# A change to a kernel

A Trainium2 kernel in raw Bass. Each change is traced through the code before it is run; then its result is given, and at the end why.

## The inputs

From the reference program:

~~~python
kernel_name = 'mk_flamingo_gated_d2_seqx_r4_202a75'
~~~

The reference program's inputs, by name, type and shape:

~~~text
x: float32 [4, 512, 256]
ctx_1024: float32 [4, 512, 256]
g_xattn: float32 [2]
g_ffn: float32 [2]
L0_xattn_Wq: float32 [256, 256]
L0_xattn_Wk: float32 [256, 256]
L0_xattn_Wv: float32 [256, 256]
L0_xattn_Wo: float32 [256, 256]
L0_ffn_w1s: float32 [256, 1024]
L0_ffn_w2s: float32 [256, 1024]
L0_ffn_w3s: float32 [1024, 256]
L0_ffn_W1: float32 [8, 256, 1024]
L0_ffn_W2: float32 [8, 256, 1024]
L0_ffn_W3: float32 [8, 1024, 256]
L0_ffn_Wg: float32 [256, 8]
L1_xattn_Wk: float32 [256, 256]
L1_xattn_Wv: float32 [256, 256]
L1_xattn_bv: float32 [256]
L1_xattn_Wq: float32 [256, 256]
L1_xattn_bq: float32 [256]
L1_xattn_Wo: float32 [256, 256]
L1_xattn_bo: float32 [256]
L1_ffn_W_exp: float32 [256, 1024]
L1_ffn_b_exp: float32 [1024]
L1_ffn_up_weights: float32 [10, 512, 2, 2]
L1_ffn_up_bias: float32 [1024]
L1_ffn_down_weights: float32 [10, 512, 2, 2]
L1_ffn_W_con: float32 [1024, 256]
L1_ffn_b_con: float32 [256]
L1_ffn_down_bias: float32 [256]
~~~

## The kernel

This version passes the check below. Parts that the changes do not touch are left out, as marked.

~~~python
from contextlib import ExitStack
import numpy as np
import concourse.bass as bass
from concourse import mybir
F32 = mybir.dt.float32
F32R = mybir.dt.float32r
I32 = mybir.dt.int32
U32 = mybir.dt.uint32
ALU = mybir.AluOpType
ACT = mybir.ActivationFunctionType
AX = mybir.AxisListType
P = 128
B, L, D = 4, 512, 256
T = B * L // P
TB = L // P
KD = D // P
NH = 16
DK = D // NH
F = 1024
KF = F // P
NE = 8
NT = T + NE - 1
# ... lines 23 to 26 left out
UNITS = T // 2
# ... lines 28 to 33 left out
def build(nc, x, ctxT, gates, wq0, wkv0, wo0, wg, wexp, wk1, wv1, wq1, wo1, bo1,
          weT, uplow, dnlow, high, cols, wc, bc, db, out):
    with ExitStack() as ctx:
# ... lines 37 to 40 left out
        def f32r(v):
            t = v.tensor
            if t.name not in twins:
                twins[t.name] = nc.alloc_sbuf_tensor_at(t.name + "_r", list(t.shape), F32R, offset=start[t.name])
            return bass.AP(tensor=twins[t.name], offset=v.offset, ap=[list(a) for a in v.ap])
# ... lines 46 to 50 left out
        ys = nc.dram_tensor("expert_rows", (NT * P, D), F32).ap()
# ... lines 52 to 54 left out
        WQ0 = sb("WQ0", [P, KD, D])
# ... lines 56 to 68 left out
        IDENT = sb("IDENT", [P, P])
# ... lines 70 to 72 left out
        GATE = sb("GATE", [P, 4])
        TG = sb("TG", [P, 4])
        IOTA8 = sb("IOTA8", [P, NE])
        IOTAM = sb("IOTAM", [P, T])
        IOTAT = sb("IOTAT", [1, NT])
        IOTAI = sb("IOTAI", [P, NE + T + NT], I32)
        IOTAX = sb("IOTAX", [P, P + 1 + NT + 1 + T], I32)
        IOTAF = sb("IOTAF", [P, P + 1 + NT + 1 + T])
        ROWNUM = IOTAF[:, 0:P]
        PARTNUM = IOTAF[:, P:P + 1]
        TILETOP = IOTAF[:, P + 1:P + 2 + NT]
        TILENUM = IOTAF[:, P + 2 + NT:P + 2 + NT + T]
        PRODQ = sb("PRODQ", [P, DK * DK * NH])
        PRODV = sb("PRODV", [P, DK * DK * NH])
        SHARED = sb("SHARED", [P, 2 * F])
        CTX = SHARED[:, 0:2 * KD * P].rearrange("p (r k t) -> p r k t", r=2, k=KD)
        PR = SHARED[:, 2 * KD * P:2 * KD * P + 2 * D].rearrange("p (r d) -> p r d", r=2)
        KV = SHARED[:, 2 * KD * P + 2 * D:2 * F].rearrange("p (r d) -> p r d", r=2)
        XN = sb("XN", [P, D])
        XH = sb("XH", [P, 2, D])
        XT = sb("XT", [P, KD, P])
# ... lines 94 to 113 left out
        INV = sb("INV", [P, NT], U32)
        SUMI = sb("SUMI", [P, NT])
        EI = sb("EI", [1, NT])
        GE = sb("GE", [1, NT, NE])
        SUM2 = sb("SUM2", [1, SLOTS, NT])
        TAB = sb("TAB", [1, 1 + SLOTS, NT], I32)
# ... lines 120 to 124 left out
        HB = SHARED[:, :].rearrange("p (r f) -> p r f", r=2)
# ... lines 126 to 138 left out
        PLACE = x2[:, after_rt:after_rt + T * 2 * NT].rearrange("p (t n) -> p t n", t=T)
        after_place = after_rt + T * 2 * NT
        TOPS = x2[:, after_place:after_place + T * (NT + 1)].rearrange("p (t n) -> p t n", t=T)
        HERE = flatV[:, KF * D:KF * D + T * P].rearrange("p (t m) -> p t m", t=T)
        TMPZ = EB[:, 1, :].rearrange("p (a d) -> p a d", a=4)
        WET = sb("WET", [P, KF, W1P])
        CTXB = [WET[:, :, :].rearrange("p c d -> p (c d)")[:, r * KD * L:(r + 1) * KD * L]
# ... lines 146 to 148 left out
        TMP = TMPH[:, :, :].rearrange("p a b -> p (a b)")
        BH = sb("BH", [P, KF])
        sf = SLOT[:, :, :].rearrange("p s w -> p (s w)")
        at = [0]
        def part(n):
            at[0] += n
            return sf[:, at[0] - n:at[0]]
# ... lines 156 to 162 stand in the diff
        H4 = part(KF * U).rearrange("p (c t) -> p c t", c=KF)
        TO = part(D)
        TY = part(D)
        CTXL1 = part(KD * L).rearrange("p (k t) -> p k t", k=KD)
        YG = part(TB * D).rearrange("p (t d) -> p t d", t=TB)
# ... lines 168 to 174 stand in the diff
        WVO = [WV1[:, k, :] for k in range(KD)]
        WVOL = [WO1[:, k, :] for k in range(KD)]
        BVB = HA[:, 0:KD, :]
        BVO = BIAS[:, 0, :]
        WEFFL = [G[:, :], HA[:, :, :].rearrange("p k t -> p (k t)")]
        MDNL = x2[:, 0:KF * D].rearrange("p (c d) -> p c d", c=KF)
        HF = [v.rearrange("p r d -> p (r d)") for v in (XS[:, :, :], XST[:, :, :, :].rearrange("p r k t -> p r (k t)"))]
# ... lines 182 to 186 left out
        STC = sb("STC", [P, TB, 6])
        MVC = sb("MVC", [P, TB, 2])
        VE = sb("VE", [P, TB])
        RS = sb("RS", [P, TB])
        BCD = sb("BCD", [P, D])
        PB = [ctx.enter_context(nc.psum_tensor(f"bank{i}", [P, 512], F32)) for i in range(8)]
        SCP = PB[0][:, 0:D]
        AOP = PB[0][:, D:2 * D]
        w_in = sem("w_in")
        wg_in = sem("wg_in")
# ... lines 197 to 207 left out
        tanh_s = sem("tanh_s")
        names = """qk_prod scores rowmax shifted exp_done sums a_ready av_read ln1_stats ln1_agg ln1_eps
        ln1_rstd xn_ready ln2_stats ln2_agg ln2_eps ln2_rstd xn2_ready x1_ready xT_done xT_sb q_done
# ... lines 211 to 222 left out
        slot_uses = sem("slot_uses")
# ... lines 224 to 239 left out
        ctx_split = sem("ctx_split")
# ... lines 241 to 244 left out
        ctx_in = [sem("ctx_in0"), sem("ctx_in1")]
# ... lines 246 to 250 left out
        d_xT_sb v_high q_high ctx_high fold_high sc_done nmax nmax_s p_done pT_done pT_hi pT_sb av_done rinv av_out x3_ready
# ... lines 252 to 254 left out
        ring_free = [sem(f"ring_free{i}") for i in range(3)]
# ... lines 256 to 279 left out
        def sweep_b(step):
            for t in range(NT + 2):
                step(lambda n: ((t - n) // 2, (t - n) % 2) if 0 <= t - n < NT else None)
        def num(jp):
            return 2 * jp[0] + jp[1]
        def tile(n):
            return n // 2, n % 2
# ... lines 287 to 299 stand in the diff
                if u and u < UNITS:
                    uses.append(("down", u - 1, 0))
            return {use: n for n, use in enumerate(uses)}
        RING = [PB[n] for n in (4, 6, 7)]
        RING_AT = ring_order()
        def ring(*use):
            n = RING_AT[use]
# ... lines 307 to 310 left out
            return bank[:, :].rearrange("p (q k t) -> p q k t", q=2, k=KD)
        def high_pair(n, bit, q):
            c0 = ((q >> bit) << (bit + 1)) | (q & ((1 << bit) - 1))
            cf = [HIC[:, n, bit, q, i:i + 1] for i in range(4)]
            if n:
                cf[1], cf[2] = cf[2], cf[1]
            return c0, c0 | (1 << bit), cf
# ... lines 318 to 324 stand in the diff
                t = 2 * j + par
                if not (isinstance(j, int) and j == 0):
                    sp.wait_ge(tile_in[par], 32 * j)
                    sp.wait_ge(s["kv_done"], t - 1)
                sp.dma_start(X[:, t, :], x[bass.ds(t * P, P), :]).then_inc(tile_in[par], 16)
                sp.dma_start(CTX[:, par, :, :],
# ... lines 331 to 333 left out
            for w, src in ((WQ0, wq0), (WKV0, wkv0)):
                sp.dma_start(w[:, :, :], src.rearrange("(k p) n -> p k n", p=P)).then_inc(w_in, 16)
            load_tile(0, 1)
            for w, src in ((WO0, wo0), (WG, wg)):
                sp.dma_start(w[:, :, :], src.rearrange("(k p) n -> p k n", p=P)).then_inc(wg_in, 16)
            sp.dma_start(GATE[:, :], gates.partition_broadcast(P)).then_inc(wg_in, 16)
# ... lines 340 to 371 left out
            for n in range(SLOTS, NE):
                base = sp.value_load(BASEI[0:1, n - 2:n - 1], min_val=1, max_val=NT + 1)
                sp.wait_ge(slot_uses, base)
                sp.dma_start(SLOT[:, n % SLOTS, :], wexp[n]).then_inc(slot_in[n % SLOTS], 16)
            sp.wait_ge(rt_ps, KF)
            def load_ctx(b):
                if b >= 2:
                    sp.wait_ge(c["sc_done"], TB * (b - 1))
                sp.dma_start(CTXB[b % 2], ctxT[:, b * L:(b + 1) * L].rearrange("(k p) t -> p k t", p=P))\
                    .then_inc(ctx_in[b % 2], 16)
            def outputs(b):
                for q in range(TB):
                    tile = b * TB + q
# ... lines 385 to 395 left out
        def _(gp):
            gp.memset(IDENT[:, :], 0.0).then_inc(consts, 1)
# ... lines 398 to 401 left out
            gp.affine_select(out=IDENT[:, :], in_=IDENT[:, :], compare_op=ALU.not_equal, fill=1.0,
# ... lines 403 to 408 left out
            gp.iota(IOTAI[:, NE + T:], pattern=[[1, NT]], base=0, channel_multiplier=0).then_inc(iotas, 1)
            gp.iota(IOTAX[:, 0:P], pattern=[[1, P]], base=0, channel_multiplier=0).then_inc(iotas, 1)
            gp.iota(IOTAX[:, P:P + 1], pattern=[[0, 1]], base=0, channel_multiplier=1).then_inc(iotas, 1)
            gp.iota(IOTAX[:, P + 1:P + 2 + NT], pattern=[[P, NT + 1]], base=0, channel_multiplier=0).then_inc(iotas, 1)
            gp.iota(IOTAX[:, P + 2 + NT:], pattern=[[1, T]], base=0, channel_multiplier=0).then_inc(iotas, 1)
# ... lines 414 to 443 left out
            def step(of):
                if (t3 := of(3)) is not None:
                    second_root(num(t3))
                if (t0 := of(0)) is not None:
# ... lines 448 to 450 left out
                    if first(t0, 1):
                        grown_up()
                    elif first(t0, 2):
                        value_bias()
                if (t1 := of(1)) is not None:
# ... lines 456 to 458 left out
                    for hf in range(2):
                        if not first(t1, 1):
# ... lines 461 to 493 left out
            def high(n, m, width, stage, at):
                for q in range(4):
# ... lines 496 to 502 left out
                    if at + q < NT:
# ... lines 504 to 527 left out
            gp.wait_ge(ys_out, 16 * NT)
            def gather(u):
                if u >= 2:
                    gp.wait_ge(x2_added, u - 1)
                for q in range(2):
                    t = 2 * u + q
                    gp.indirect_dma_start(out=YG[:, t % TB, :], out_offset=None, in_=ys,
# ... lines 535 to 545 left out
            for u in range(UNITS):
                if u + 2 < UNITS:
                    gather(u + 2)
                if u + 2 < UNITS:
# ... lines 550 to 552 left out
        def _(pe):
            def product(dst, lhs, rhs, chunks, signal=None):
                for k in range(chunks):
                    last = pe.matmul(dst, lhs(k), rhs(k), start=(k == 0), stop=(k == chunks - 1))
                if signal is not None:
                    last.then_inc(signal, 1)
            def flip(bank, src, signal, n=KD):
                for k in range(n):
                    last = pe.transpose(bank[:, k * P:(k + 1) * P], src[:, k * P:(k + 1) * P], IDENT[:, :])
                last.then_inc(signal, 1)
            pe.nop().then_inc(slot_uses, 1)
# ... lines 564 to 567 left out
            def up_half(t3, hf):
                n = 2 * num(t3) + hf
                for bank, w, done, free in ((PB[6], W1, "h1_done", "gelu_done"),
                                            (PB[7], W2, "h2_done", "mult_done")):
                    if not (first(t3, 1) and hf == 0):
                        pe.wait_ge(s[free], n)
                    for q in range(4):
                        m = 4 * hf + q
                        product(bank[:, q * P:(q + 1) * P], lambda k: w[:, k, m * P:(m + 1) * P],
                                lambda k: X2T[:, t3[1], k, :], KD, s[done] if q == 3 else None)
            def attended(t3):
                n3 = num(t3)
                pe.wait_ge(s["a_ready"], n3 + 1)
                if first(t3, 1):
                    pe.wait_ge(wg_in, 48)
# ... lines 583 to 585 left out
                flip(PB[3], AO[:, :], s["aT_done"])
            def out_rows(t3):
                n3 = num(t3)
                pe.wait_ge(s["aT_sb"], n3 + 1)
                if not first(t3, 1):
                    pe.wait_ge(s["lg_sb"], n3)
                product(PB[5][:, 0:D], lambda k: AT[:, k, :], lambda k: WO0[:, k, :], KD, s["o_done"])
            def down_rows(t4):
                n4 = num(t4)
                pe.wait_ge(s["mult_done"], 2 * n4 + 2)
                if not first(t4, 1):
                    pe.wait_ge(s["y_added"], n4)
                product(PB[2][:, 0:D], lambda k: HA[:, k, :], lambda k: W3[:, k, :], KF, s["y_done"])
            def normal_rows(t3):
                pe.wait_ge(s["xn2_ready"], num(t3) + 1)
                flip(PB[3], XH[:, t3[1], :], s["x2T_done"])
            def gate(t3):
                pe.wait_ge(s["x2T_sb"], num(t3) + 1)
                product(PB[5][:, 0:NE], lambda k: X2T[:, t3[1], k, :], lambda k: WG[:, k, :], KD, s["gate_done"])
            def step(of):
                t0, t3, t4 = of(0), of(3), of(4)
                if t3 is not None:
                    attended(t3)
# ... lines 609 to 620 stand in the diff
                    if first(t0, 2) and not first(t0, 1):
                        pair_products()
                if t4 is not None:
# ... lines 624 to 643 stand in the diff
                    for m in range(KD):
                        product(bank[:, m * D:(m + 1) * D], lambda k: a[:, k, m * P:(m + 1) * P], lambda k: b[:, k, :],
                                KD, pair_ps if m == KD - 1 else None)
                for m in range(KD):
                    product(PB[2][:, m:m + 1], lambda k: WK1[:, k, m * P:(m + 1) * P], lambda k: BQ[:, k:k + 1], KD,
                            pair_ps if m == KD - 1 else None)
            def fold_up():
                pe.wait_ge(pair_sb, 3)
                pe.wait_ge(bvb_ready, KD)
                product(PB[2][:, 0:D], lambda k: BVB[:, k, :], lambda k: WO1[:, k, :], KD, pair_ps)
                pe.wait_ge(e_up, 1)
                pe.wait_ge(we_in, 16)
                for m in range(KF):
                    if m >= 2:
                        pe.wait_ge(rt_sb, m - 1)
                    product(PB[6 + m % 2][:, 0:W1P], lambda k: GROW[:, 1, m * P:(m + 1) * P],
# ... lines 660 to 674 left out
            def inverse():
                for t in range(T):
                    if t % 8 == 0:
                        pe.wait_ge(here_ok, 3 + t // 8)
                    last = pe.matmul(PB[4][:, 0:2 * NT], f32r(HERE[:, t, :]), f32r(PLACE[:, t, :]),
# ... lines 680 to 708 left out
            def step_b(of):
                t0, t1, t2 = of(0), of(1), of(2)
                if t2 is not None:
                    n2 = num(t2)
                    slot2 = held_for.pop(n2)[0]
                    for r, free in enumerate(("hT_a", "hT_d")):
                        pe.wait_ge(e["b_mult"], 2 * n2 + 1 + r)
                        if not first(t2, 1):
                            pe.wait_ge(e[free], n2)
                        flip(PB[5 + r], HB[:, t2[1], r * 512:(r + 1) * 512], e["hT_done"], 4)
                if t0 is not None:
                    n = num(t0)
                    pe.wait_ge(xs_in[t0[1]], 16 * t0[0] + 16)
                    if not first(t0, 1):
                        pe.wait_ge(e["sT_sb"], n)
                    flip(PB[0], XS[:, t0[1], :], e["sT_done"])
                if t1 is not None:
# ... lines 726 to 730 left out
                    for hf in range(2):
                        for bank, at, done, free in ((PB[1 + hf], 0, "b_h1", "b_gelu"),
                                                     (PB[3 + hf], KD * F, "b_h2", "b_mult")):
                            if not first(t1, 1):
                                pe.wait_ge(e[free], 2 * n + hf - 1)
                            elif hf == 1:
                                pe.wait_ge(s["y_added"], T)
                            product(bank[:, :], lambda k: XST[:, t1[1], k, :],
# ... lines 739 to 741 left out
                if t2 is not None:
                    pe.wait_ge(e["hT_a"], n2 + 1)
                    pe.wait_ge(e["hT_d"], n2 + 1)
                    if not first(t2, 1):
                        pe.wait_ge(e["by_sb"], n2)
                    product(PB[7][:, 0:D], lambda k: HBT[:, k, :],
                            lambda k: SLOT[:, bass.ds(slot2, 1), 2 * KD * F + k * D:
                                           2 * KD * F + (k + 1) * D].rearrange("p o f -> p (o f)"),
                            KF, slot_uses)
                if t0 is not None and num(t0) + 1 < NT:
                    held_for[num(t0) + 1] = placed(num(t0) + 1)
            sweep_b(step_b)
            def fill(use, make):
                bank, k, before = ring(*use)
                if before:
                    pe.wait_ge(ring_free[k], before)
                make(bank, ring_full[k])
            def flips(bank, at, u, ready, signal):
                for q in range(2):
                    pe.wait_ge(c[ready], 2 * u + q + 1)
                    for k in range(KD):
                        last = pe.transpose(bank[:, (KD * q + k) * P:(KD * q + k + 1) * P],
                                            XNC[:, at + q, k * P:(k + 1) * P], IDENT[:, :])
# ... lines 765 to 773 left out
            def queries(u):
                pe.wait_ge(c["c_xT_sb"], u + 1)
                def make(bank, full):
                    for m in range(KD):
                        at = slice(m * P, (m + 1) * P)
                        parts(bank[:, m * U:(m + 1) * U], lambda k: (WQK[k][:, at], WQKL[k][:, at]),
                              lambda k: (XN3T[:, k, :], XN3TL[:, k, :]), KD, full if m == KD - 1 else None)
                fill(("queries", u), make)
            def values(b, r):
                pe.wait_ge(ctx_split, b + 1)
                cx, cl = CTXH[b % 2], CTXB[b % 2]
                def make(bank, full):
                    for h in range(2):
                        at = slice((2 * r + h) * P, (2 * r + h + 1) * P)
                        parts(bank[:, h * D:(h + 1) * D], lambda k: (cx[:, k, at], cl[:, k, at]),
                              lambda k: (WVO[k], WVOL[k]), KD, full if h else None)
                fill(("values", b, r), make)
# ... lines 791 to 798 left out
            def down(d, q):
                pe.wait_ge(c["h_split"], 4 * d + 4)
                if d == 0:
                    for i in range(4):
                        _, k, before = ring("fold", i)
                        pe.wait_ge(ring_free[k], before + 1)
# ... lines 805 to 808 left out
            def scores(n):
                b, at = n // TB, slice(n % 2 * P, (n % 2 + 1) * P)
                if n % 2 == 0:
                    _, k, before = ring("queries", n // 2)
                    pe.wait_ge(ring_free[k], before + 1)
                if n:
                    pe.wait_ge(c["p_done"], n)
                parts(PB[1][:, :], lambda k: (QT[:, k, at], QTL[:, k, at]),
                      lambda k: (CTXH[b % 2][:, k, :], CTXB[b % 2][:, k, :]), KD, c["sc_done"])
            def flip_weights(n):
# ... lines 819 to 821 left out
                flip(PB[2], PS[:, n % 2, :], c["pT_done"], TB)
            def attend(n):
                if n % TB == 0:
                    for r in range(2):
                        _, k, before = ring("values", n // TB, r)
                        pe.wait_ge(ring_free[k], before + 1)
                pe.wait_ge(c["pT_sb"], n + 1)
# ... lines 829 to 835 stand in the diff
                    fold(3)
                if has_down:
                    down(u - 2, 1)
                if has_up:
                    flips(PB[5], 2, u - 1, "d_xn", "d_xT")
                flip_weights(2 * u)
                scores(2 * u + 1)
                if has_up:
                    up(u - 1, 0)
                attend(2 * u)
                if has_up:
                    up(u - 1, 1)
                flip_weights(2 * u + 1)
                if has_next:
                    flips(PB[0], 0, u + 1, "c_xn", "c_xT")
                if has_up:
                    up(u - 1, 2)
                    up(u - 1, 3)
                attend(2 * u + 1)
                if has_values:
                    for r in range(2):
                        values((u + 1) // 2, r)
                if has_next:
                    queries(u + 1)
                if has_up:
                    down(u - 1, 0)
            def last_rows():
                d = UNITS - 1
# ... lines 864 to 886 left out
            def fold_down():
                pe.wait_ge(rt_high, 1)
                pe.wait_ge(e["hT_d"], NT)
                pe.wait_ge(e["by_sb"], NT)
                for n in range(KF):
# ... lines 892 to 894 left out
                    for h in range(2):
                        last = pe.transpose(FOLD[n % 4][:, h * P:(h + 1) * P],
                                            RT[:, m0 + h, k * P:(k + 1) * P], IDENT[:, :])
                    last.then_inc(wm_ps, 1)
            def fold(i):
                def make(bank, full):
                    for h in range(2):
                        m = 2 * i + h
                        product(bank[:, h * D:(h + 1) * D], lambda k: EC[:, m * P:(m + 1) * P],
                                lambda k: Z[:, m, :], 1, full if h else None)
                fill(("fold", i), make)
            pe.wait_ge(c_in, 16 * 5)
            fold_down()
            pe.wait_ge(pair_split, 2)
            values(0, 0)
# ... lines 910 to 915 stand in the diff
            fold(2)
            sweep_cd(unit)
# ... lines 918 to 925 stand in the diff
                if not first(t4, 1):
                    act.wait_ge(s["mult_done"], n - 1)
                act.activation(G[:, hf * 512:(hf + 1) * 512], PB[6][:, :], ACT.Gelu).then_inc(s["gelu_done"], 1)
            def attended(t3):
                act.wait_ge(s["aT_done"], num(t3) + 1)
                act.activation(AT[:, :, :].rearrange("p k t -> p (k t)"), PB[3][:, 0:D], ACT.Copy)\
                    .then_inc(s["aT_sb"], 1)
            def normal_rows(t3):
# ... lines 934 to 939 stand in the diff
            def step(of):
                t0, t1, t3, t4 = of(0), of(1), of(3), of(4)
                if t4 is not None:
                    gelu(t4, 0)
                if t3 is not None:
# ... lines 945 to 950 stand in the diff
                    if not first(t0, 2):
# ... lines 952 to 958 stand in the diff
                    act.wait_ge(s["shifted"], n1 + 1)
                    if not first(t1, 2):
                        act.wait_ge(s["av_prod"], 2 * n1 - 2)
                        act.wait_ge(s["sums"], n1 - 1)
                    act.activation(PR[:, t1[1], :], SC[:, :], ACT.Exp, scale=float(DK) ** -0.5)\
# ... lines 964 to 973 stand in the diff
                    fold_up()
            def pair_products():
                for n, (dst, src) in enumerate(((WQ1[:, :, :].rearrange("p k d -> p (k d)"), PB[6][:, :]),
                                                (WV1[:, :, :].rearrange("p k d -> p (k d)"), PB[7][:, :]),
                                                (BK[:, :], PB[2][:, 0:KD]))):
                    act.wait_ge(pair_ps, n + 1)
                    act.activation(dst, src, ACT.Copy).then_inc(pair_sb, 1)
            def fold_up():
                act.wait_ge(pair_ps, 4)
                act.activation(BVO, PB[2][:, 0:D], ACT.Copy).then_inc(pair_sb, 1)
                for m in range(KF):
                    act.wait_ge(rt_ps, m + 1)
                    act.activation(RT[:, m, :], PB[6 + m % 2][:, 0:W1P], ACT.Copy).then_inc(rt_sb, 1)
# ... lines 987 to 1002 left out
            def step_b(of):
                t0, t1, t2 = of(0), of(1), of(2)
                if t2 is not None:
                    n2 = num(t2)
                    act.wait_ge(e["hT_done"], 2 * n2 + 1)
                    act.activation(HBT[:, 0:4, :].rearrange("p k t -> p (k t)"), PB[5][:, :], ACT.Copy)\
                        .then_inc(e["hT_a"], 1)
                if t0 is not None:
                    n = num(t0)
                    act.wait_ge(e["sT_done"], n + 1)
                    act.activation(XST[:, t0[1], :, :].rearrange("p k t -> p (k t)"), PB[0][:, 0:D], ACT.Copy)\
                        .then_inc(e["sT_sb"], 1)
                if t1 is not None:
                    n = num(t1)
                    for hf in range(2):
                        act.wait_ge(e["b_h1"], 2 * n + hf + 1)
                        if not first(t1, 1):
# ... lines 1020 to 1022 left out
                if t2 is not None:
                    act.wait_ge(slot_uses, n2 + 2)
                    if not first(t2, 1):
                        act.wait_ge(ys_out, 16 * n2)
                    act.activation(YS[:, :], PB[7][:, 0:D], ACT.Copy).then_inc(e["by_sb"], 1)
# ... lines 1028 to 1031 left out
            def copies(bank, u, turned, dst, signal):
                act.wait_ge(c[turned], u + 1)
                act.activation(f32r(pair(dst)), by_row_tile(bank), ACT.Copy).then_inc(c[signal], 1)
            def queries(u):
                bank, k, before = ring("queries", u)
                act.wait_ge(ring_full[k], before + 1)
                for m in range(KD):
                    act.activation(f32r(QT[:, m, :]), bank[:, m * U:(m + 1) * U], ACT.Identity,
                                   bias=BK[:, m:m + 1]).then_inc(c["q_high"], 1)
# ... lines 1041 to 1047 stand in the diff
                n = 4 * d + i
                act.wait_ge(ring_full[k], before + 1)
                if n >= 2:
                    act.wait_ge(c["h_split"], n - 1)
                for h, signal in enumerate((c["h_first"], ring_free[k])):
                    m = 2 * i + h
                    act.activation(HF[i % 2][:, h * U:(h + 1) * U], bank[:, h * U:(h + 1) * U], ACT.Gelu,
                                   bias=BH[:, m:m + 1]).then_inc(signal, 1)
                act.wait_ge(c["h_first"], n + 1)
                act.wait_ge(ring_free[k], before + 1)
                act.activation(f32r(H4[:, 2 * i:2 * i + 2, :].rearrange("p c t -> p (c t)")), HF[i % 2], ACT.Copy)\
# ... lines 1059 to 1067 left out
            def context(b):
                act.wait_ge(ctx_in[b % 2], 16 * (b // 2) + 16)
                act.activation(f32r(CTXH[b % 2].rearrange("p k t -> p (k t)")),
                               CTXB[b % 2].rearrange("p k t -> p (k t)"), ACT.Copy).then_inc(c["ctx_high"], 1)
            def flipped_weights(n):
                act.wait_ge(c["pT_done"], n + 1)
                act.activation(f32r(PT.rearrange("p k t -> p (k t)")), PB[2][:, :], ACT.Copy)\
                    .then_inc(c["pT_hi"], 1)
            def unit(u, has_up, has_down, has_next, has_second, has_values):
                weights(2 * u)
                if u == 0:
                    fold(3)
                if has_up:
                    copies(PB[5], u - 1, "d_xT", XN4T, "d_xT_hi")
                flipped_weights(2 * u)
                weights(2 * u + 1)
                if has_up:
                    hidden(u - 1, 0)
                    hidden(u - 1, 1)
                flipped_weights(2 * u + 1)
                if has_next:
                    copies(PB[0], u + 1, "c_xT", XN3T, "c_xT_hi")
                if has_up:
                    hidden(u - 1, 2)
                    hidden(u - 1, 3)
                if has_values:
                    for r in range(2):
# ... lines 1095 to 1101 stand in the diff
                act.wait_ge(wm_ps, n + 1)
                act.activation(f32r(WEFF[:, k, m0 * P:(m0 + 2) * P]), FOLD[n % 4][:, 0:2 * P], ACT.Copy)\
                    .then_inc(wm_high, 1)
            def fold(i):
                bank, k, before = ring("fold", i)
                act.wait_ge(ring_full[k], before + 1)
                act.activation(f32r(MDN[:, 2 * i:2 * i + 2, :].rearrange("p c d -> p (c d)")), bank[:, :], ACT.Copy)\
                    .then_inc(c["fold_high"], 1)
# ... lines 1110 to 1115 stand in the diff
            fold(2)
            sweep_cd(unit)
            copies(PB[5], UNITS - 1, "d_xT", XN4T, "d_xT_hi")
            for i in range(4):
                hidden(UNITS - 1, i)
        @block.vector
        def _(dve):
# ... lines 1123 to 1126 left out
            def scores(t1):
                n, par = num(t1), t1[1]
                dve.wait_ge(s["q_done"], n + 1)
                dve.wait_ge(s["kv_sb"], n + 1)
                dve.tensor_tensor(
# ... lines 1132 to 1134 left out
                    ALU.mult).then_inc(s["qk_prod"], 1)
            def score_sums(t1):
                dve.wait_ge(s["qk_prod"], num(t1) + 1)
# ... lines 1138 to 1140 left out
            def add_attended(t3):
                n3 = num(t3)
                dve.wait_ge(s["o_done"], n3 + 1)
                if first(t3, 1):
                    dve.wait_ge(tanh_s, 1)
                dve.scalar_tensor_tensor(X[:, n3, :], PB[5][:, 0:D], TG[:, 0:1], X[:, n3, :],
# ... lines 1147 to 1159 left out
            def shift(t1):
                n = num(t1)
                dve.wait_ge(s["rowmax"], n + 1)
                if not first(t1, 1):
# ... lines 1164 to 1172 left out
            def normal_rows(t3):
                n3 = num(t3)
                dve.wait_ge(s["ln2_rstd"], n3 + 1)
                if not first(t3, 2):
# ... lines 1177 to 1180 left out
            def attended(t2):
# ... lines 1182 to 1194 left out
                if not first(t2, 1):
# ... lines 1196 to 1199 left out
            def add_shared(t4):
                n4 = num(t4)
                dve.wait_ge(s["y_done"], n4 + 1)
                dve.scalar_tensor_tensor(X[:, n4, :], PB[2][:, 0:D], TG[:, 2:3], X[:, n4, :],
                                         ALU.mult, ALU.add).then_inc(s["y_added"], 1)
            def step(of):
# ... lines 1206 to 1238 left out
                if t0 is not None:
                    n0 = num(t0)
                    dve.wait_ge(s["ln1_rstd"], n0 + 1)
                    if not first(t0, 1):
                        dve.wait_ge(s["xT_done"], n0)
                    dve.tensor_scalar(XN[:, :], X[:, n0, :], MV[:, 0, 0:1], MV[:, 0, 3:4],
                                      ALU.subtract, ALU.mult).then_inc(s["xn_ready"], 1)
# ... lines 1246 to 1312 left out
            def places():
# ... lines 1314 to 1325 left out
                link(dve.tensor_tensor(TOPS, col(POSF[:, :], NT + 1), row(TILETOP, T), ALU.is_ge))
                link(dve.tensor_reduce(POSM[:, :], TOPS[:, :, 1:], AX.X, ALU.add))
            def one_hots():
                link(dve.scalar_tensor_tensor(POSM[:, :], POSM[:, :], -float(P), POSF[:, :], ALU.mult, ALU.add))
                link(dve.tensor_tensor(TOPS[:, :, 0:NT], TOPS[:, :, 0:NT], TOPS[:, :, 1:], ALU.subtract))
                dve.tensor_tensor(f32r(PLACE[:, :, 0:NT]), TOPS[:, :, 0:NT], col(TILENUM, NT), ALU.mult)\
                    .then_inc(here_ok, 1)
                dve.tensor_scalar(f32r(PLACE[:, :, NT:]), TOPS[:, :, 0:NT], PARTNUM, None, ALU.mult)\
# ... lines 1334 to 1339 left out
            def inverse():
                dve.wait_ge(inv_ps, 1)
                dve.tensor_copy(SUMI[:, :], PB[4][:, NT:2 * NT]).then_inc(inv_ok, 1)
                dve.wait_ge(inv_ok, 1)
                dve.scalar_tensor_tensor(INV[:, :], PB[4][:, 0:NT], float(P), SUMI[:, :], ALU.mult, ALU.add)\
                    .then_inc(inv_ok, 1)
            def expert_of_tiles():
                b1 = BASE[0:1, :]
                link(dve.tensor_tensor(GE[:, :, :], row(b1, NT), col(IOTAT[:, :], NE), ALU.is_le))
                link(dve.tensor_reduce(EI[:, :], GE[:, :, :], AX.X, ALU.add))
                link(dve.tensor_scalar(EI[:, :], EI[:, :], -1.0, None, ALU.add))
                link(dve.tensor_tensor(GE[:, :, :], row(IOTA8[0:1, :], NT), col(EI[:, :], NE), ALU.is_le))
# ... lines 1352 to 1361 left out
            dve.tensor_copy(IOTAT[:, :], IOTAI[0:1, NE + T:NE + T + NT]).then_inc(iotaf, 1)
# ... lines 1363 to 1368 left out
            def step_b(of):
# ... lines 1370 to 1375 left out
                if t1 is not None:
                    n = num(t1)
                    for hf in range(2):
                        dve.wait_ge(e["b_gelu"], 2 * n + hf + 1)
                        dve.wait_ge(e["b_h2"], 2 * n + hf + 1)
                        if not first(t1, 2):
# ... lines 1382 to 1385 left out
                if t0 is not None and first(t0, 4):
# ... lines 1387 to 1390 left out
                elif t0 is not None and first(t0, 6):
# ... lines 1392 to 1402 left out
            def lower(lo, value, high, done):
                dve.tensor_tensor(f32r(lo), value, rounded(high), ALU.subtract).then_inc(done, 1)
            def first_stage(q):
                c0, c1, cf = high_pair(1, HIGH - 1, q)
                for i, (src, k) in enumerate(((c0, 0), (c1, 1), (c0, 2), (c1, 3))):
                    dve.tensor_scalar(TMPZ[:, i, :], Z[:, src, :], cf[k], None, ALU.mult).then_inc(z_first, 1)
                dve.wait_ge(z_first, 6 * q + 4)
                dve.tensor_tensor(Z[:, c0, :], TMPZ[:, 0, :], TMPZ[:, 1, :], ALU.add).then_inc(z_first, 1)
                dve.tensor_tensor(Z[:, c1, :], TMPZ[:, 2, :], TMPZ[:, 3, :], ALU.add).then_inc(z_first, 1)
# ... lines 1412 to 1422 stand in the diff
            for n in range(KF):
                k, m0 = n // 4, 2 * (n % 4)
# ... lines 1425 to 1430 stand in the diff
                lower(MDNL[:, 2 * i:2 * i + 2, :].rearrange("p c d -> p (c d)"), bank[:, :],
                      MDN[:, 2 * i:2 * i + 2, :].rearrange("p c d -> p (c d)"), ring_free[k])
            def lower_context(b):
                dve.wait_ge(c["ctx_high"], b + 1)
                low, high = [v[b % 2].rearrange("p k t -> p (k t)") for v in (CTXB, CTXH)]
                lower(low, low, high, ctx_split)
            def lower_values(b, r):
# ... lines 1438 to 1445 stand in the diff
                for m in range(KD):
                    last = dve.scalar_tensor_tensor(f32r(QTL[:, m, :]), bank[:, m * U:(m + 1) * U], BK[:, m:m + 1],
                                                    rounded(QT[:, m, :]), ALU.add, ALU.subtract)
                last.then_inc(ring_free[k], 1)
            def lower_rows(bank, u, high, dst, lo, signal):
                dve.wait_ge(c[high], u + 1)
                lower(pair(lo), by_row_tile(bank), pair(dst), c[signal])
            def lower_hidden(d, i):
                dve.wait_ge(c["h_high"], 4 * d + i + 1)
                lower(H4L[:, 2 * i:2 * i + 2, :].rearrange("p c t -> p (c t)"), HF[i % 2],
# ... lines 1456 to 1463 left out
            def norm_rows(u, at, rstd, turned, ready):
                dve.wait_ge(c[rstd], u + 1)
                if u:
                    dve.wait_ge(c[turned], u)
# ... lines 1468 to 1470 left out
            def next_rows(u):
                dve.wait_ge(gathered[u % 2], 32 * (u // 2) + 32)
                at = slice(2 * u % TB, 2 * u % TB + 2)
                dve.scalar_tensor_tensor(X[:, 2 * u:2 * u + 2, :], YG[:, at, :], TG[:, 2:3], X[:, 2 * u:2 * u + 2, :],
# ... lines 1475 to 1480 left out
            def finish(m, bank, full, value, freed):
# ... lines 1482 to 1486 left out
                dve.scalar_tensor_tensor(X[:, m, :], TY, TG[:, 3:4], X[:, m, :], ALU.mult, ALU.add)\
                    .then_inc(c["fin_ready"], 1)
            def finish_ring(d, q):
                bank, k, before = ring("down", d, q)
                finish(2 * d + q, bank, ring_full[k], before + 1, ring_free[k])
# ... lines 1492 to 1499 left out
            def shares(m):
# ... lines 1501 to 1503 left out
                lower(PTL.rearrange("p k t -> p (k t)"), PB[2][:, :], PT.rearrange("p k t -> p (k t)"), c["pT_sb"])
            def attended(m):
                dve.wait_ge(c["av_done"], m + 1)
# ... lines 1507 to 1510 left out
                dve.scalar_tensor_tensor(X[:, m, :], TO, TG[:, 1:2], X[:, m, :], ALU.mult, ALU.add)\
# ... lines 1512 to 1514 left out
            def unit(u, has_up, has_down, has_next, has_second, has_values):
                largest(2 * u)
                if u == 0:
                    lower_fold(3)
                    norm_rows(1, 0, "c_rstd", "c_xT", "c_xn")
                if has_down:
                    finish_ring(u - 2, 1)
                if has_up:
                    lower_rows(PB[5], u - 1, "d_xT_hi", XN4T, XN4TL, "d_xT_sb")
                shares(2 * u)
                largest(2 * u + 1)
                if has_up:
                    lower_hidden(u - 1, 0)
                attended(2 * u)
                if has_up:
                    lower_hidden(u - 1, 1)
                shares(2 * u + 1)
                if has_next:
                    lower_rows(PB[0], u + 1, "c_xT_hi", XN3T, XN3TL, "c_xT_sb")
                if has_second:
                    next_rows(u + 2)
                    next_stats(u + 2)
                if has_up:
                    lower_hidden(u - 1, 2)
                    lower_hidden(u - 1, 3)
                attended(2 * u + 1)
                norm_eps(u, 2, "d_agg", "d_eps")
                if has_values:
                    for r in range(2):
                        lower_values((u + 1) // 2, r)
                if has_next:
                    lower_queries(u + 1)
# ... lines 1547 to 1563 stand in the diff
            next_stats(1)
            lower_queries(0)
            lower_fold(2)
            sweep_cd(unit)
            finish_ring(UNITS - 2, 1)
            lower_rows(PB[5], UNITS - 1, "d_xT_hi", XN4T, XN4TL, "d_xT_sb")
            for i in range(4):
                lower_hidden(UNITS - 1, i)
# ... lines 1572 to 1624 left out
~~~

## The check

Each version is built for the chip and then run in the instruction-level simulator with its race detector on. The run must end, and the outputs must be finite and agree with the reference within bounds. A version can fail by a data race, a semaphore race, a deadlock, NaN or inf, wrong values, a read of memory that it has not written, or a refusal by the build. The simulator fills memory that was never written with NaN and refuses most reads of bytes that still belong to an earlier tile.

## Change 1, to the kernel above

~~~diff
--- before.py
+++ after.py
@@ -156,7 +156,7 @@
         XN3T = part(KD * U).rearrange("p (k t) -> p k t", k=KD)
         XN4T = part(KD * U).rearrange("p (k t) -> p k t", k=KD)
         QT = part(KD * U).rearrange("p (k t) -> p k t", k=KD)
-        V1 = part(TB * D).rearrange("p (t d) -> p t d", t=TB)
+        V1 = [part(TB * D).rearrange("p (t d) -> p t d", t=TB) for _ in range(2)]
         PS = part(2 * L).rearrange("p (r t) -> p r t", r=2)
         PT = part(L).rearrange("p (k t) -> p k t", k=TB)
         XNC = part(TB * D).rearrange("p (r d) -> p r d", r=TB)
@@ -168,7 +168,7 @@
         XN3TL, XN4TL, QTL = [part(KD * U).rearrange("p (k t) -> p k t", k=KD) for _ in range(3)]
         PTL = part(L).rearrange("p (k t) -> p k t", k=TB)
         assert at[0] <= SLOTS * WS
-        V1L = SHARED[:, 0:TB * D].rearrange("p (t d) -> p t d", t=TB)
+        V1L = [SHARED[:, r * TB * D:(r + 1) * TB * D].rearrange("p (t d) -> p t d", t=TB) for r in range(2)]
         CTXH = [WKV0[:, :, :].rearrange("p a b -> p (a b)").rearrange("p (k t) -> p k t", k=KD), CTXL1]
         WQK = [WQ1[:, k, :] for k in range(KD)]
         WQKL = [WK1[:, k, :] for k in range(KD)]
@@ -287,13 +287,14 @@
         def first(jp, n):
             return isinstance(jp[0], int) and num(jp) < n
         def ring_order():
-            uses = [("values", 0, 0), ("values", 0, 1), ("fold", 0), ("fold", 1), ("queries", 0), ("fold", 2), ("fold", 3)]
+            uses = [("values", 0, 0), ("values", 0, 1), ("fold", 0), ("values", 1, 0), ("values", 1, 1), ("fold", 1),
+                    ("queries", 0), ("fold", 2), ("fold", 3)]
             for u in range(UNITS + 1):
                 if u >= 2:
                     uses.append(("down", u - 2, 1))
                 if u:
                     uses += [("up", u - 1, i) for i in range(4)]
-                if u % 2 and u + 1 < UNITS:
+                if u > 1 and u % 2 and u + 1 < UNITS:
                     uses += [("values", (u + 1) // 2, r) for r in range(2)]
                 if u + 1 < UNITS:
                     uses.append(("queries", u + 1))
@@ -318,7 +319,8 @@
         FOLD = [PB[n] for n in (6, 7, 1, 2)]
         def sweep_cd(unit):
             for u in range(UNITS):
-                unit(u, u > 0, u > 1, u + 1 < UNITS, u + 2 < UNITS, u % 2 == 1 and u + 1 < UNITS)
+                unit(u, u > 0, u > 1, u + 1 < UNITS, u + 2 < UNITS,
+                     u > 1 and u % 2 == 1 and u + 1 < UNITS)
         @block.sync
         def _(sp):
             def load_tile(j, par):
@@ -609,12 +611,15 @@
                     out_rows(t3)
                 if t4 is not None:
                     up_half(t4, 1)
+                if t0 is not None and first(t0, 1):
+                    warm(PB[0], 8)
+                    turned(t0)
+                    pe.wait_ge(w_in, 32)
+                    queries(t0)
                 if t0 is not None:
                     n = num(t0)
                     pe.wait_ge(tile_in[t0[1]], 32 * t0[0] + 32)
-                    if first(t0, 1):
-                        pe.wait_ge(w_in, 32)
-                    else:
+                    if not first(t0, 1):
                         pe.wait_ge(s["kv_sb"], n)
                     product(PB[4][:, :], lambda k: CTX[:, t0[1], k, :], lambda k: WKV0[:, k, :], KD,
                             s["kv_done"])
@@ -624,20 +629,27 @@
                     down_rows(t4)
                 if t3 is not None:
                     normal_rows(t3)
-                if t0 is not None:
-                    pe.wait_ge(s["xn_ready"], n + 1)
-                    if not first(t0, 1):
-                        pe.wait_ge(s["qk_prod"], n)
-                    flip(PB[1], XN[:, :], s["xT_done"])
+                if t0 is not None and not first(t0, 1):
+                    turned(t0)
                 if t3 is not None:
                     gate(t3)
-                if t0 is not None:
-                    pe.wait_ge(s["xT_sb"], n + 1)
-                    product(PB[1][:, 0:D], lambda k: XT[:, k, :], lambda k: WQ0[:, k, :], KD, s["q_done"])
+                if t0 is not None and not first(t0, 1):
+                    queries(t0)
                 if t3 is not None:
                     up_half(t3, 0)
                 if t0 is not None and first(t0, 2) and not first(t0, 1):
                     fold_up()
+            def warm(bank, n):
+                for _ in range(n):
+                    pe.matmul(bank[:, 0:P], IDENT[:, :], IDENT[:, :], start=True, stop=True)
+            def turned(t0):
+                pe.wait_ge(s["xn_ready"], num(t0) + 1)
+                if not first(t0, 1):
+                    pe.wait_ge(s["qk_prod"], num(t0))
+                flip(PB[1], XN[:, :], s["xT_done"])
+            def queries(t0):
+                pe.wait_ge(s["xT_sb"], num(t0) + 1)
+                product(PB[1][:, 0:D], lambda k: XT[:, k, :], lambda k: WQ0[:, k, :], KD, s["q_done"])
             def pair_products():
                 pe.wait_ge(c_in, 16 * 5)
                 for bank, a, b in ((PB[6], WQ1, WK1), (PB[7], WV1, WO1)):
@@ -829,7 +841,7 @@
                 if n:
                     pe.wait_ge(c["av_out"], n)
                 parts(PB[3][:, 0:D], lambda k: (PT[:, k, :], PTL[:, k, :]),
-                      lambda k: (V1[:, k, :], V1L[:, k, :]), TB, c["av_done"])
+                      lambda k: (V1[n // TB % 2][:, k, :], V1L[n // TB % 2][:, k, :]), TB, c["av_done"])
             def unit(u, has_up, has_down, has_next, has_second, has_values):
                 scores(2 * u)
                 if u == 0:
@@ -910,6 +922,8 @@
             pe.wait_ge(wm_sb, KF)
             values(0, 1)
             fold(0)
+            for r in range(2):
+                values(1, r)
             flips(PB[0], 0, 0, "c_xn", "c_xT")
             fold(1)
             queries(0)
@@ -918,8 +932,6 @@
             last_rows()
         @block.scalar
         def _(act):
-            act.wait_ge(wg_in, 48)
-            act.activation(TG[:, :], GATE[:, :], ACT.Tanh).then_inc(tanh_s, 1)
             def gelu(t4, hf):
                 n = 2 * num(t4) + hf
                 act.wait_ge(s["h1_done"], n + 1)
@@ -934,6 +946,10 @@
                 act.wait_ge(s["x2T_done"], num(t3) + 1)
                 act.activation(X2T[:, t3[1], :, :].rearrange("p k t -> p (k t)"), PB[3][:, 0:D], ACT.Copy)\
                     .then_inc(s["x2T_sb"], 1)
+            def turned(t0):
+                act.wait_ge(s["xT_done"], num(t0) + 1)
+                act.activation(XT[:, :, :].rearrange("p k t -> p (k t)"), PB[1][:, 0:D], ACT.Copy)\
+                    .then_inc(s["xT_sb"], 1)
             def logits(t3):
                 act.wait_ge(s["gate_done"], num(t3) + 1)
                 act.activation(LG[:, num(t3), :], PB[5][:, 0:NE], ACT.Copy).then_inc(s["lg_sb"], 1)
@@ -945,6 +961,8 @@
                     attended(t3)
                 if t4 is not None:
                     gelu(t4, 1)
+                if t0 is not None and first(t0, 1):
+                    turned(t0)
                 if t0 is not None:
                     n = num(t0)
                     act.wait_ge(s["kv_done"], n + 1)
@@ -952,7 +970,10 @@
                         act.wait_ge(s["qk_prod"], n - 1)
                         act.wait_ge(s["av_prod"], 2 * n - 2)
                     act.activation(KV[:, t0[1], :], PB[4][:, :], ACT.Copy).then_inc(s["kv_sb"], 1)
-                    if first(t0, 2) and not first(t0, 1):
+                    if first(t0, 1):
+                        act.wait_ge(wg_in, 48)
+                        act.activation(TG[:, :], GATE[:, :], ACT.Tanh).then_inc(tanh_s, 1)
+                    elif first(t0, 2):
                         pair_products()
                 if t1 is not None:
                     n1 = num(t1)
@@ -964,10 +985,8 @@
                         .then_inc(s["exp_done"], 1)
                 if t3 is not None:
                     normal_rows(t3)
-                if t0 is not None:
-                    act.wait_ge(s["xT_done"], num(t0) + 1)
-                    act.activation(XT[:, :, :].rearrange("p k t -> p (k t)"), PB[1][:, 0:D], ACT.Copy)\
-                        .then_inc(s["xT_sb"], 1)
+                if t0 is not None and not first(t0, 1):
+                    turned(t0)
                 if t3 is not None:
                     logits(t3)
                 if t0 is not None and first(t0, 2) and not first(t0, 1):
@@ -1041,7 +1060,7 @@
             def values(b, r):
                 bank, k, before = ring("values", b, r)
                 act.wait_ge(ring_full[k], before + 1)
-                act.activation(f32r(V1[:, 2 * r:2 * r + 2, :].rearrange("p t d -> p (t d)")), bank[:, :],
+                act.activation(f32r(V1[b % 2][:, 2 * r:2 * r + 2, :].rearrange("p t d -> p (t d)")), bank[:, :],
                                ACT.Copy).then_inc(c["v_high"], 1)
             def hidden(d, i):
                 bank, k, before = ring("up", d, i)
@@ -1095,7 +1114,7 @@
                         values((u + 1) // 2, r)
                 if has_next:
                     queries(u + 1)
-                if has_second and u % 2 == 0:
+                if has_second and u and u % 2 == 0:
                     context(u // 2 + 1)
             for n in range(KF):
                 k, m0 = n // 4, 2 * (n % 4)
@@ -1110,6 +1129,8 @@
             values(0, 0)
             values(0, 1)
             fold(0)
+            for r in range(2):
+                values(1, r)
             copies(PB[0], 0, "c_xT", XN3T, "c_xT_hi")
             fold(1)
             queries(0)
@@ -1412,11 +1433,13 @@
                 dve.wait_ge(z_first, 6 * q + 6)
             sweep_b(step_b)
             dve.wait_ge(pair_sb, 4)
-            dve.wait_ge(ctx_in[0], 16)
-            flat = [v[0].rearrange("p k t -> p (k t)") for v in (CTXB, CTXH)]
-            dve.tensor_copy(f32r(flat[1]), flat[0]).then_inc(c["ctx_high"], 1)
-            dve.wait_ge(c["ctx_high"], 1)
-            lower(flat[0], flat[0], flat[1], ctx_split)
+            def split_context(b):
+                dve.wait_ge(ctx_in[b], 16)
+                flat = [v[b].rearrange("p k t -> p (k t)") for v in (CTXB, CTXH)]
+                dve.tensor_copy(f32r(flat[1]), flat[0]).then_inc(c["ctx_high"], 1)
+                dve.wait_ge(c["ctx_high"], b + 1)
+                lower(flat[0], flat[0], flat[1], ctx_split)
+            split_context(0)
             dve.wait_ge(late_in, 16 * 4)
             dve.tensor_tensor(BCD[:, :], BIAS[:, 2, :], BIAS[:, 3, :], ALU.add).then_inc(bcd_ready, 1)
             dve.tensor_tensor(BVO, BVO, BIAS[:, 1, :], ALU.add).then_inc(bcd_ready, 1)
@@ -1425,6 +1448,8 @@
                 dve.wait_ge(wm_high, n + 1)
                 lower(WEFFL[k][:, m0 * P:(m0 + 2) * P], FOLD[n % 4][:, 0:2 * P],
                       WEFF[:, k, m0 * P:(m0 + 2) * P], wm_sb)
+            dve.wait_ge(slot_uses, NT + 1)
+            split_context(1)
             def lower_fold(i):
                 bank, k, _ = ring("fold", i)
                 dve.wait_ge(c["fold_high"], i + 1)
@@ -1438,8 +1463,8 @@
                 bank, k, _ = ring("values", b, r)
                 at = slice(2 * r, 2 * r + 2)
                 dve.wait_ge(c["v_high"], 2 * b + r + 1)
-                lower(V1L[:, at, :].rearrange("p t d -> p (t d)"), bank[:, :],
-                      V1[:, at, :].rearrange("p t d -> p (t d)"), ring_free[k])
+                lower(V1L[b % 2][:, at, :].rearrange("p t d -> p (t d)"), bank[:, :],
+                      V1[b % 2][:, at, :].rearrange("p t d -> p (t d)"), ring_free[k])
             def lower_queries(u):
                 bank, k, _ = ring("queries", u)
                 dve.wait_ge(c["q_high"], KD * u + KD)
@@ -1547,17 +1572,19 @@
                 norm_rows(u, 2, "d_rstd", "d_xT", "d_xn")
                 if has_second:
                     norm_rows(u + 2, 0, "c_rstd", "c_xT", "c_xn")
-                if has_second and u % 2 == 0:
+                if has_second and u and u % 2 == 0:
                     lower_context(u // 2 + 1)
                 if has_up:
                     finish_ring(u - 1, 0)
             dve.wait_ge(bcd_ready, 2)
             lower_values(0, 0)
+            lower_values(0, 1)
+            lower_fold(0)
             next_rows(0)
             next_stats(0)
-            lower_values(0, 1)
+            lower_values(1, 0)
             norm_rows(0, 0, "c_rstd", "c_xT", "c_xn")
-            lower_fold(0)
+            lower_values(1, 1)
             lower_rows(PB[0], 0, "c_xT_hi", XN3T, XN3TL, "c_xT_sb")
             lower_fold(1)
             next_rows(1)
~~~

### Trace

1. Hunks in order.
- V1 becomes two `part(TB * D)` views of SLOT, moving every later part up 1024 floats. V1L becomes two halves of SHARED.
- `ring_order` puts values(1, 0) and values(1, 1) before fold 1, and drops them from unit 1. `sweep_cd` drops has_values at u = 1.
- PE: at the first tile, 8 warm matmuls into PB[0], then transpose and query product before the KV product. `turned`, `queries` and `warm` are new functions.
- PE `attend` picks V1 and V1L by `n // TB % 2`. The PE prefix gains values(1, r).
- ACT: tanh moves behind the first KV copy, and the first XT copy goes ahead of it. V1 is indexed by b, `context(1)` is dropped, and the prefix gains values(1, r).
- DVE: `split_context(0)` and `split_context(1)`, the second behind `slot_uses >= NT + 1`. Lower calls are indexed and reordered.

2. Does SLOT hold the larger parts? U = 256, since `bank[:, m * U:(m + 1) * U]` with m < 2 fills a 512 bank. In floats: XN3T, XN4T, QT 1536; V1 2048 (3584); PS 1024 (4608); PT 512 (5120); XNC 1024 (6144); H4 2048 (8192); TO and TY 512 (8704); CTXL1 1024 (9728); YG 1024 (10752); three lows 1536 (12288); PTL 512 (12800). The slot read `2 * KD * F + (k + 1) * D` with k = 7 gives WS = 6144. The limit is 12288 for SLOTS = 2 and 18432 for SLOTS = 3, so the constant decides the assert, and its line is left out.

3. What do the printed lines say about SLOTS? Expert n goes to `SLOT[:, n % SLOTS, :]` after `slot_uses >= BASEI[n - 2]`. EI counts `BASE <= t` and subtracts 1, so BASE is an exclusive start. If BASEI is BASE plus one for the opening nop, the wait means that tiles of experts up to n - 3 are done, which frees the slot of expert n - 3: three slots. With two slots, n = 2 would read BASEI[0], a constant 1, and overwrite a slot at once. Three slots fit by 5632 floats. A shifted BASEI would permit two, and the conversion is unseen. This remains a risk, not a finding.

4. First PE step: `warm(PB[0], 8)` reads IDENT in fp32 and writes 128 columns of one bank, which is legal. Who orders IDENT's writes? The old first flip also read IDENT, with `xn_ready` waited on directly before it in the printed step. The lines after the PE nop are left out, so whether a consts wait stands there is unseen. As for PB[0], its views are SCP and AOP. DVE scores wait for `q_done >= 1`, incremented by a later matmul. The Trainium skill (TensorE) says that matmuls complete in program order, so the warm writes land before any score write.

5. Can the reordered first step lock? PE: warm, `xn_ready >= 1`, flip, `w_in >= 32` (two loads of 16), `xT_sb >= 1`, query product, `tile_in >= 32`, KV. ACT: `xT_done >= 1`, XT copy, `kv_done >= 1`, KV copy, `wg_in >= 48` (WO0, WG, GATE), tanh. The DVE line for `xn_ready` waits on `ln1_rstd`, not on KV. SP loads for j = 0 have no waits. Everything advances. From t0 = 1 the old order holds, and `elif first(t0, 2)` still selects tile 1 alone for `pair_products`. PB[1] is still read by ACT before the query product overwrites it.

6. TG is now later. DVE's first printed use, `add_attended`, waits for `tanh_s >= 1`, so the write is ordered. Python names: PE's later `def queries(u)` rebinds the name. Phase A must emit before phase B, and that `def` comes after `sweep_b(step_b)`, so the one-argument tile version is the one used in phase A.

7. Ring by hand, index mod 3: v00 k0, v01 k1, f0 k2, v10 k0, v11 k1, f1 k2, q0 k0, f2 k1, f3 k2. PE, ACT and DVE all follow it. PE values(1,0) wants ring_free[0] >= 1, given by lower_values(0,0). values(1,1) wants ring_free[1] >= 1, from lower_values(0,1), now ahead of next_rows. Flips then need c_xn. DVE reaches norm_rows(0) after lower_values(1,0), which needs v_high 3 and so only PE's earlier values(1,0). lower_values(1,1) needs v_high 4, also ahead of the flips on PE. fold(1) wants ring_free[2] >= 1 from lower_fold(0); queries(0) wants ring_free[0] >= 2 from lower_values(1,0); fold(2) wants ring_free[1] >= 2. No cycle appears.

8. Later units: at u = 3 the values are for batch 2, at u = 5 batch 3, and u = 7 has none; `ring_order` has the same condition. v_high runs 1, 2, 3, 4, then 5 for (2, 0), which equals 2b + r + 1. attend(4) to attend(7) use V1[1]; attend(8) uses V1[0]. Overwriting V1[0] at u = 3 follows PE's values(2), issued after attend(7), hence after attend(3).

9. Context 1: PE waits for `ctx_split >= 2`. DVE waits for `ctx_in[1] >= 16`, copies to CTXH[1], waits for `ctx_high >= 2`, then subtracts. That wait covers the same-engine read-after-write which the Trainium skill (VectorE) warns of. ACT's next is context(2) at u = 2, making ctx_high 3, as `lower_context(2)` expects. load_ctx(2) waits for sc_done 4 and load_ctx(3) for 8, so neither overwrites CTXB under batch 0 or batch 1 scores. The call of load_ctx(1) is left out; its body has no wait for b < 2.

10. CTXH[1] is CTXL1 inside SLOT. Is the DVE write there safe? `slot_uses` is 1 from the nop plus one per tile's last down matmul, so NT + 1 = 24 means all expert matmuls are complete. Could an expert's DMA still be flying? BASE[7] is at most 22, so tile 22 belongs to expert 7; PE's slot_in waits for it are in omitted lines. The guard itself stands before `split_context(1)`.

11. V1L[1] is SHARED[:, 1024:2048], which was HB[:, 1, :]. Tile 21 used it last. PE's flips read it, and PE later inc'd `slot_uses` to 24, which DVE waited for. DVE's writes to HB precede those flips. The printed KV is the same half, used in phase A; other aliases of that half would be in omitted lines.

12. lower_fold(0) writes MDNL over x2's start, and DVE has already waited for `wm_high >= KF`, after every RT transpose. Moving it ahead of next_rows changes nothing it reads.

13. Weighing: no race, lock or count error follows from the printed lines. The riskiest new access is DVE's early write of CTXH[1] in SLOT, closed by `dve.wait_ge(slot_uses, NT + 1)`. The residual danger is the SLOT assert if only two slots exist, which would be a build refusal, with an unseen alias or IDENT wait behind it. The forecast is a pass.

Verdict before the run: it passes the check (chance of passing: 76 in 100).

### Result

The version passed the check. It also gave the right result on a Trainium2 chip.

## Why change 1 passed

A near version failed with a semaphore race:

~~~text
SemaphoreRace: Activation (I-7863) increments semaphore 225:ctx_high from 1 to 2 and is not ordered after DVE (I-9139)'s wait for it >= 1, which can be met by DVE (I-9137) (incremented it to 1) and also by this update: on hardware the wait may pass after either.
~~~

From that version to this one:

~~~diff
--- before.py
+++ after.py
@@ -613,5 +613,5 @@
                     up_half(t4, 1)
                 if t0 is not None and first(t0, 1):
-                    warm(PB[0], 24)
+                    warm(PB[0], 8)
                     turned(t0)
                     pe.wait_ge(w_in, 32)
@@ -1117,5 +1117,4 @@
                 if has_second and u and u % 2 == 0:
                     context(u // 2 + 1)
-            context(1)
             for n in range(KF):
                 k, m0 = n // 4, 2 * (n % 4)
@@ -1435,9 +1434,11 @@
             sweep_b(step_b)
             dve.wait_ge(pair_sb, 4)
-            dve.wait_ge(ctx_in[0], 16)
-            flat = [v[0].rearrange("p k t -> p (k t)") for v in (CTXB, CTXH)]
-            dve.tensor_copy(f32r(flat[1]), flat[0]).then_inc(c["ctx_high"], 1)
-            dve.wait_ge(c["ctx_high"], 1)
-            lower(flat[0], flat[0], flat[1], ctx_split)
+            def split_context(b):
+                dve.wait_ge(ctx_in[b], 16)
+                flat = [v[b].rearrange("p k t -> p (k t)") for v in (CTXB, CTXH)]
+                dve.tensor_copy(f32r(flat[1]), flat[0]).then_inc(c["ctx_high"], 1)
+                dve.wait_ge(c["ctx_high"], b + 1)
+                lower(flat[0], flat[0], flat[1], ctx_split)
+            split_context(0)
             dve.wait_ge(late_in, 16 * 4)
             dve.tensor_tensor(BCD[:, :], BIAS[:, 2, :], BIAS[:, 3, :], ALU.add).then_inc(bcd_ready, 1)
@@ -1448,4 +1449,6 @@
                 lower(WEFFL[k][:, m0 * P:(m0 + 2) * P], FOLD[n % 4][:, 0:2 * P],
                       WEFF[:, k, m0 * P:(m0 + 2) * P], wm_sb)
+            dve.wait_ge(slot_uses, NT + 1)
+            split_context(1)
             def lower_fold(i):
                 bank, k, _ = ring("fold", i)
@@ -1575,5 +1578,4 @@
                     finish_ring(u - 1, 0)
             dve.wait_ge(bcd_ready, 2)
-            lower_context(1)
             lower_values(0, 0)
             lower_values(0, 1)
~~~

The easiest place to break was the early split of context 1, which shares `ctx_high` and writes `CTXH[1]` inside SLOT. In the near version ACT ran `context(1)`, waiting only for `ctx_in[1]`, while DVE's first copy and its `dve.wait_ge(c["ctx_high"], 1)` belonged to context 0. The message names this: Activation I-7863's increment is unordered with DVE I-9139's wait, which I-9137 or ACT could meet. An early ACT increment could therefore release DVE's subtract before its own copy had finished.

Here `context(1)` is gone and DVE does both splits. `ctx_high` goes 1, then 2, all from DVE, and each wait is `b + 1`. ACT's first increment is `context(2)`. It needs the third context load, which waits for `sc_done >= 4`. ACT's earlier values(1, r) copies already depend on PE's `ctx_split >= 2`, raised after DVE's second `ctx_high` wait. So no foreign increment can meet either wait. The rule behind the message is that any increment other than the intended one that could meet a wait must be ordered after that wait or after the increments that the wait counts.

`dve.wait_ge(slot_uses, NT + 1)` (24) states that the SLOT write comes after every expert matmul. The printed chain already implies it: DVE's `wm_high` waits follow PE's wait for `by_sb >= NT`, and ACT's last `by_sb` increment follows `slot_uses >= 24`.

The trace in hindsight. The forecast was right. Step 9 decided it: it gives `ctx_high` 2 to DVE and 3 to ACT's `context(2)`, though it does not spell out the order between DVE's wait and that ACT increment, which runs through `ctx_split`. Step 10 closes the SLOT overlap. Recounted: 12800 floats against 18432 leaves 5632; `NT + 1` is 24. Steps 2 and 3 (value of `SLOTS`, the BASEI conversion), 4 (IDENT wait), 6 (where phase A is swept), 9 (call of load_ctx(1)), 10 (slot_in waits) and 11 (other aliases) rested on left-out lines. The pass settles the SLOTS assert, and for the simulated run the IDENT order and aliases; the chip run gave the right result.

To carry over. When a one-off operation is moved between engines that increment the same semaphore, list every incrementer and check that each one able to meet an earlier wait is ordered after that wait or after the increments that the wait counts, not merely that the counts add up.
